# A change to a kernel

A Trainium2 kernel in Tile. Each change is traced through the code before it is run; then its result is given, and at the end why.

## The inputs

From the reference program:

~~~python
kernel_name = 'mk_gnn_preln_d4_gnn_r16_1c521f'
~~~

The reference program's inputs, by name, type and shape:

~~~text
x: float32 [3125, 256]
src: int32 [103125]
dst: int32 [103125]
edge_attr_18: float32 [103125, 18]
edge_attr_64: float32 [103125, 64]
edge_type_8: int32 [103125]
edge_weight: float32 [103125]
L0_gnn_Wqkv: float32 [256, 512]
L0_gnn_bqkv: float32 [512]
L0_gnn_Wk_rpe: float32 [18, 128]
L0_gnn_bk_rpe: float32 [128]
L0_gnn_Wq_rpe: float32 [18, 128]
L0_gnn_bq_rpe: float32 [128]
L1_gnn_Wq: float32 [256, 256]
L1_gnn_bq: float32 [256]
L1_gnn_Wk: float32 [256, 256]
L1_gnn_bk: float32 [256]
L1_gnn_Wv: float32 [256, 256]
L1_gnn_bv: float32 [256]
L1_gnn_We: float32 [64, 32]
L1_gnn_be: float32 [32]
L1_gnn_Wo: float32 [256, 256]
L1_gnn_bo: float32 [256]
L1_gnn_ln1_g: float32 [256]
L1_gnn_ln1_b: float32 [256]
L1_gnn_ln2_g: float32 [256]
L1_gnn_ln2_b: float32 [256]
L1_gnn_W1: float32 [256, 1024]
L1_gnn_b1: float32 [1024]
L1_gnn_W2: float32 [1024, 256]
L1_gnn_b2: float32 [256]
L1_gnn_alpha: float32 [1]
L1_gnn_beta: float32 [1]
L2_gnn_weight: float32 [8, 256, 256]
L2_gnn_gamma: float32 [256]
L2_gnn_beta: float32 [256]
L3_gnn_W: float32 [256, 256]
L3_gnn_attn_l: float32 [4, 64]
L3_gnn_attn_r: float32 [4, 64]
L3_gnn_bias: float32 [256]
~~~

## The kernel

This version passes the check below. Parts that the changes do not touch are left out, as marked.

~~~python
import numpy as np
import concourse.bacc as bacc
import concourse.bass as bass
import concourse.tile as tile
from concourse import mybir
from concourse.bass_utils import run_bass_kernel_spmd
F32 = mybir.dt.float32
F32R = mybir.dt.float32r
BF16 = mybir.dt.bfloat16
I32 = mybir.dt.int32
I16 = mybir.dt.int16
AF = mybir.ActivationFunctionType
OP = mybir.AluOpType
AX = mybir.AxisListType
PSUM = bass.MemoryType.PSUM
DRAM = bass.MemoryType.DRAM
N, E, D = 3125, 103125, 256
NB, B = 125, 25
CT = 34
CAP = 128 * CT
EP = E + CAP
HT = 806
HG = 269
BIG = 1.0e30
EW = 128 * 840
RW = 400
def run(steps):
    while True:
        try:
            next(steps)
        except StopIteration as e:
            return e.value
class Active:
    def __init__(self):
        self.steps = []
    def add(self, steps, first=False):
        self.steps.insert(0 if first else len(self.steps), steps)
    def advance(self):
        for a in list(self.steps):
            if next(a, 0) is not None:
                self.steps.remove(a)
class Gnn:
    def __init__(self, tc, I, O):
        self.tc, self.nc, self.I, self.O = tc, tc.nc, I, O
        self.behind = []
    def pool(self, name, bufs, space=None):
        return (self.tc.tile_pool(name=name, bufs=bufs, space=space) if space
                else self.tc.tile_pool(name=name, bufs=bufs))
    def rstd(self, pool, mv, P=NB, tag=""):
# ... lines 50 to 57 left out
        nc.vector.scalar_tensor_tensor(nm, mv[:, 0:1], -1.0, rs, op0=OP.mult, op1=OP.mult)
        return rs, nm
    def pause(self, n):
        for _ in range(n):
# ... lines 62 to 73 left out
    def transpose(self, pool, ps, x, name, gb=None, tag="tp"):
        nc = self.nc
        p = ps.tile([128, 2, NB], F32, name=tag)
        for k in range(2):
            nc.tensor.transpose(p[:, k], x[:, k * 128:(k + 1) * 128], self.ident[:NB, :NB])
        yield from self.pause(2)
        t = pool.tile([128, 2, NB], F32, name=name)
        if gb is None:
            nc.scalar.copy(t, p)
        else:
            for k in range(2):
                nc.scalar.activation(t[:, k], p[:, k], AF.Identity, scale=gb[:, 0, k:k + 1], bias=gb[:, 1, k:k + 1])
        return t
# ... lines 87 to 91 left out
    def split(self, hilo, x):
        nc = self.nc
        nc.scalar.copy(hilo[:, 0], x)
        nc.vector.tensor_sub(hilo[:, 1], x, hilo[:, 0].bitcast(F32))
    def split3(self, pool, parts, x, scale=1.0):
# ... lines 97 to 101 left out
        nc.vector.scalar_tensor_tensor(r, x, scale, parts[:, 0], op0=OP.mult, op1=OP.subtract)
        yield
        nc.scalar.copy(parts[:, 1], r)
        yield
        yield
        nc.vector.tensor_sub(parts[:, 2], r, parts[:, 1])
    def bcast_row(self, t, src):
        P, n = t.shape
        self.nc.sync.dma_start(t, bass.AP(tensor=src.tensor, offset=src.offset, ap=[[0, P], [1, n]]))
    def columns(self, pool, name, g, b):
        t = pool.tile([128, 2, 2], F32, name=name)
        self.nc.sync.dma_start(t[:, 0], g.rearrange("(k p) -> p k", p=128))
        self.nc.sync.dma_start(t[:, 1], b.rearrange("(k p) -> p k", p=128))
        return t
    def load_w(self, t, w):
        self.nc.sync.dma_start(t, w.rearrange("(k p) n -> p k n", p=128))
    def run(self, upto=4):
        tc, nc = self.tc, self.nc
# ... lines 120 to 128 stand in the diff
            with cmp.Else():
                self.l0_edges()
                self.l0_attend()
                if upto > 1:
                    self.l1()
                if upto > 2:
                    self.l2()
                if upto > 3:
                    self.l3()
                else:
                    self.nc.sync.dma_start(self.O["out"], (self.X1, self.X2, self.X3)[upto - 1])
    def constants(self):
        nc, c = self.nc, self.c
        self.iota_f = c.tile([128, 128], F32, name="iota_f")
        nc.gpsimd.iota(self.iota_f, pattern=[[1, 128]], base=0, channel_multiplier=0,
                       allow_small_or_imprecise_dtypes=True)
        self.iota_p = c.tile([128, 1], F32, name="iota_p")
        nc.gpsimd.iota(self.iota_p, pattern=[[0, 1]], base=0, channel_multiplier=1,
                       allow_small_or_imprecise_dtypes=True)
        self.iota_n = c.tile([128, B + 1], F32, name="iota_n")
        nc.gpsimd.iota(self.iota_n, pattern=[[NB, B + 1]], base=0, channel_multiplier=0,
                       allow_small_or_imprecise_dtypes=True)
        self.ident = c.tile([128, 128], F32, name="ident")
        nc.vector.tensor_scalar(self.ident, self.iota_f, self.iota_p, None, op0=OP.is_equal)
        self.identb = c.tile([128, 128], BF16, name="identb")
        nc.vector.tensor_copy(self.identb, self.ident)
        self.ones = c.tile([128, 128], F32, name="ones")
        nc.vector.memset(self.ones, 1.0)
        self.next = c.tile([128, 1], BF16, name="next")
        nc.vector.tensor_scalar_add(self.next, self.iota_p, 1.0)
        self.mhalf = c.tile([128, 1], F32, name="mhalf")
        nc.vector.memset(self.mhalf, -0.5)
        self.flag = c.tile([1, 1], I32, name="flag")
        self.xn = c.tile([NB, 2, B], F32, name="xn")
        self.rp_dst = c.tile([1, B + 1], I32, name="rp_dst")
        self.rp_src = c.tile([1, B + 1], I32, name="rp_src")
        self.S0 = c.tile([NB, B], F32, name="S0")
        self.mid = c.tile([NB, B], F32, name="mid")
        self.half = c.tile([NB, B], F32, name="half")
    def memory(self):
# ... lines 169 to 171 left out
        self.R = d.tile([EP, RW], F32, name="R")
        self.EAS = d.tile([2, 19, EW], F32, name="EAS")
        self.EPD = d.tile([B, CAP, 32], F32, name="EPD")
# ... lines 175 to 184 left out
        self.DLR = d.tile([B, CT, 128], BF16, name="DLR")
        self.LOR = d.tile([B, CT, 128], BF16, name="LOR")
        sh = [128, B, CT]
        self.srcD = d.tile(sh, I32, name="srcD")
        self.ixD = d.tile(sh, I32, name="ixD")
        self.ewD = d.tile(sh, F32, name="ewD")
        self.dlD = d.tile(sh, F32, name="dlD")
        self.hiD = d.tile(sh, BF16, name="hiD")
        self.loD = d.tile(sh, BF16, name="loD")
        self.badD = d.tile(sh, F32, name="badD")
        self.BD = d.tile([B, 2], I32, name="BD")
        self.BS = d.tile([B, 2], I32, name="BS")
        self.BASE = d.tile([B, 128], F32, name="BASE")
        self.SPAN = d.tile([B, NB, 2], F32, name="SPAN")
        self.FIRST = d.tile([HT + 1, 1], F32, name="FIRST")
    def offset(self, row, b, eng=None):
        eng = eng or self.nc.sync
        if len(self.behind) > 1 and eng is self.nc.sync:
            with self.tc.issue_after(self.behind[-2].ins):
                return eng.value_load(row[0:1, b:b + 1], min_val=0, max_val=E)
        return eng.value_load(row[0:1, b:b + 1], min_val=0, max_val=E)
    def keep(self, pool, src, dt, name):
        t = pool.tile([128, B, CT], dt, name=name)
        self.nc.sync.dma_start(t, src)
        return t
    def prologue(self, a, w, ps):
        tc, nc, I = self.tc, self.nc, self.I
        dg = a.tile([128, HT], I32, name="dg")
        nc.sync.dma_start(dg, I["dst"][:128 * HT].rearrange("(p t) -> p t", p=128))
        sg = a.tile([128, HT], I32, name="sg")
# ... lines 215 to 220 stand in the diff
        nc.vector.tensor_scalar_add(lim, self.iota_n, -0.5)
        for b in range(1, B + 1):
            if b % 2:
                j = w.tile([128, HT], BF16, name="j", bufs=1)
                nc.vector.tensor_scalar(j, dg, float(NB * b), 0.0, op0=OP.is_lt, op1=OP.add,
                                        accum_out=cnt[:, 0, b:b + 1])
            else:
                j = w.tile([128, HT], BF16, name="js", bufs=1)
                nc.scalar.activation(j, dg, AF.Sign, bias=lim[:, b:b + 1], scale=-1.0,
                                     accum_out=cnt[:, 1, b:b + 1])
        ev = cnt[:, :, 2::2]
# ... lines 232 to 295 stand in the diff
        for k, rp, bd in ((1, self.rp_dst, self.BD), (2, self.rp_src, self.BS)):
            cn = a.tile([1, B], F32, name="cn%d" % k)
            nc.vector.tensor_sub(cn, rp[:, 1:], rp[:, :B])
            nc.vector.tensor_scalar(cn, cn, CAP + 0.5, 0.0, op0=OP.is_gt, op1=OP.add,
                                    accum_out=u[:, k:k + 1])
            bi = a.tile([1, B, 2], I32, name="bi%d" % k)
            nc.vector.tensor_scalar(bi[:, :, 0], rp[:, :B], -63.5, 1.0 / 128, op0=OP.add, op1=OP.mult)
            nc.vector.tensor_scalar(bi[:, :, 1], rp[:, 1:], 63.5, 1.0 / 128, op0=OP.add, op1=OP.mult)
            if k == 1:
                nc.vector.tensor_scalar_mul(bi, bi, u[:, 3:4])
                uh = a.tile([1, 1], F32, name="uh")
# ... lines 307 to 315 stand in the diff
        ft = a.tile([3, 269], F32, name="ft")
        nc.gpsimd.iota(ft, pattern=[[128, 269]], base=0, channel_multiplier=269 * 128,
                       allow_small_or_imprecise_dtypes=True)
        nc.sync.dma_start(self.FIRST.rearrange("(p t) o -> p (t o)", p=3), ft)
        sp = a.tile([NB, B, 2], F32, name="sp")
# ... lines 321 to 376 stand in the diff
    def l0_weights(self, pool):
        self.w0 = pool.tile([128, 2, 512], F32, name="w0")
        self.load_w(self.w0, self.I["L0_gnn_Wqkv"])
        self.b0 = pool.tile([1, 512], F32, name="b0")
        self.nc.sync.dma_start(self.b0, self.I["L0_gnn_bqkv"].rearrange("(o n) -> o n", o=1))
    def l0_table(self, w, ps, b, kv2):
        nc = self.nc
        sl = slice(b * NB, (b + 1) * NB)
        x = w.tile([NB, D], F32, name="x")
        nc.sync.dma_start(x, self.I["x"][sl])
        yield from self.pause(4)
        nc.scalar.activation(x, x, AF.Relu, bias=self.xn[:, 1, b:b + 1], scale=self.xn[:, 0, b:b + 1])
        yield from self.pause(2)
        hT = yield from self.transpose(w, ps, x, "hT", tag="ep")
        yield from self.pause(2)
        p = ps.tile([NB, 512], F32, name="ep")
        nc.tensor.matmul(p, lhsT=self.ones[0:1, :NB], rhs=self.b0, start=True, stop=False)
# ... lines 394 to 397 left out
        nc.scalar.copy(kv2[:, 0], p[:, 128:])
# ... lines 399 to 404 left out
    def rows_of(self, pool, rows, b, t0, t1, name, bufs=None):
        r = pool.tile([NB, (t1 - t0) * 128], BF16, name=name, bufs=bufs)
        self.nc.sync.dma_start(r, bass.AP(tensor=rows.tensor, offset=rows.offset + (b * CT + t0) * 128,
                                          ap=[[0, NB], [1, (t1 - t0) * 128]]))
        return r
    def onehot_edges(self, eng, o, ids, t0, t1):
        n = t1 - t0
        eng.tensor_tensor(
            o, ids[:, t0:t1, None].to_broadcast([128, n, NB]),
            self.iota_f[:, None, :NB].to_broadcast([128, n, NB]), op=OP.is_equal)
        return o
    def onehot_act(self, pool, neg, t0, t1, name):
# ... lines 417 to 420 left out
        nc.scalar.activation(o, o, AF.Relu, bias=self.ones[:, 0:1], scale=-1.0)
        return o
    def l0_edges(self):
        tc, nc, I = self.tc, self.nc, self.I
        G = CT // 2
        with (self.pool("e0", 1) as c, self.pool("ew", 2) as w, self.pool("er", 3) as w3,
              self.pool("erow", 9) as rw, self.pool("eps", 2, PSUM) as ps, self.pool("eps1", 1, PSUM) as ps1,
              tc.manual_schedule()):
# ... lines 429 to 438 left out
            eas = [c.tile([128, CAP], F32R, name="eas%d" % i) for i in range(2)]
            for e in eas:
                nc.vector.tensor_copy(e.rearrange("p (a n) -> p a n", n=256),
                                      zr[:, None, :256].to_broadcast([128, 17, 256]))
# ... lines 443 to 449 left out
            nc.vector.tensor_scalar(mask, self.iota_f, self.iota_p, -2.0, op0=OP.is_le, op1=OP.mult)
# ... lines 451 to 453 left out
            lo = self.keep(c, self.loD, BF16, "lo")
            hi = self.keep(c, self.hiD, BF16, "hi")
            bad = self.keep(c, self.badD, F32, "bad")
            kvs, ohls, poss, Xs, hot, ps_, rows, m2s, active = {}, {}, {}, {}, {}, {}, {}, {}, Active()
            done = set()
            def load_ids(b):
                if b < B:
                    ohls[b] = self.rows_of(c, self.LOR, b, 0, CT, "ohl")
            def loads(b):
                v = nc.sync.value_load(self.rp_dst[0:1, b:b + 1], min_val=0, max_val=E)
                for k in range(2):
                    nc.sync.dma_start(eas[b % 2][32 * k:32 * k + 19].bitcast(F32), self.EAS[k][:, bass.ds(v, CAP)])
                    yield from self.pause(4)
            def places(b):
                ohl = ohls[b]
                for i in range(2):
                    h = slice(i * CAP // 2, (i + 1) * CAP // 2)
                    nc.vector.tensor_scalar(ohl[:, h], ohl[:, h], self.iota_p[:NB], None, op0=OP.is_equal)
                    yield
                oh = w.tile([128, B, CT], BF16, name="oh")
                nc.vector.tensor_tensor(oh, hi[:, b, None].to_broadcast([128, B, CT]), nit[:, :B], op=OP.is_equal)
                yield
                m2 = m2s[b] = c.tile([128, 2, CT, B], F32, name="m2")
                active.add(earlier(b, oh))
                ol = c.tile([128, NB, CT], BF16, name="ol")
                for i in range(5):
                    h = slice(i * B, (i + 1) * B)
                    nc.vector.tensor_tensor(ol[:, h], lo[:, b, None].to_broadcast([128, B, CT]), nit[:, h],
# ... lines 482 to 484 left out
                for g in range(2):
                    p = ps1.tile([128, 17, B], F32, name="sm", bufs=2)
                    for u in range(17):
                        t = g * 17 + u
                        nc.tensor.matmul(p[:NB, u], lhsT=ol[:, :, t], rhs=oh[:, :, t], start=True, stop=True)
# ... lines 490 to 492 left out
                    nc.scalar.copy(Xn[:, :, 1 + g * 17:18 + g * 17].rearrange("p h t -> p t h"), p[:NB])
# ... lines 494 to 497 left out
                nc.vector.tensor_tensor_scan(X.rearrange(f), keep[:NB].rearrange(f), Xn.rearrange(f), 0.0,
                                             op0=OP.mult, op1=OP.add)
                yield from self.pause(2)
                Xp = w.tile([NB, 2, B, CT + 1], BF16, name="Xs")
                nc.scalar.copy(Xp[:, 0], X)
# ... lines 503 to 505 left out
                for g in range(2):
                    p = ps1.tile([128, 17, B], F32, name="sm", bufs=2)
# ... lines 508 to 515 left out
                    nc.vector.tensor_mul(m2[:, 1, g * 17:(g + 1) * 17], p,
                                         oh[:, :, g * 17:(g + 1) * 17].rearrange("p h t -> p t h"))
# ... lines 518 to 528 left out
                poss[b] = w.tile([128, CT], I32, name="pos")
                nc.vector.tensor_add(poss[b], rk[:, 0], bad[:, b])
            def earlier(b, oh):
                ohl, m2 = ohls[b], m2s[b]
                last = None
                for t0 in range(0, CT, 4):
# ... lines 535 to 548 left out
                    q = ps1.tile([128, 17, B], F32, name="sm", bufs=2)
                    for i in range(n):
                        nc.tensor.matmul(q[:, i], lhsT=m[:, i], rhs=oh[:, :, t0 + i], start=True, stop=True)
                    last = (m2[:, 0, t0:t0 + n], q[:, :n], oh[:, :, t0:t0 + n].rearrange("p h t -> p t h"))
# ... lines 553 to 556 left out
            def features(b):
                v = nc.sync.value_load(self.rp_dst[0:1, b:b + 1], min_val=0, max_val=E)
                tiles = [(t, min(8, CT - t)) for t in range(0, CT, 8)]
                es = []
                def load(t0, n):
                    es.append(w.tile([65, n * 128], F32, name="e64", bufs=3))
                    nc.sync.dma_start(es[-1], I["ea64"][:, bass.ds(v + t0 * 128, n * 128)])
# ... lines 564 to 566 left out
                for i, (t0, n) in enumerate(tiles):
# ... lines 568 to 576 left out
                    nc.scalar.copy(ep[:, :n], p[:, :n])
                    yield
                    nc.sync.dma_start(self.EPD[b, t0 * 128:(t0 + n) * 128].rearrange("(p t) c -> p t c", p=128), ep[:, :n])
            def onehot(k, part):
                b, g = divmod(k, G)
                if g % 4 == 0:
                    n = min(8, CT - 2 * g) * 128
                    if part == 0:
                        hot[k] = self.rows_of(w3, self.DLR, b, 2 * g, 2 * g + n // 128, "ohr", 4)
# ... lines 586 to 589 left out
            def project(k, u, part):
# ... lines 591 to 594 left out
                if part == 0:
                    for h in range(2):
                        nc.tensor.matmul(p[:, u, 0:256], lhsT=eas[b % 2][:, t::CT], rhs=rp2[:, h], start=h == 0,
# ... lines 598 to 603 left out
            def row(k, part):
                if part == 0:
                    rows[k] = [rw.tile([128, 2, RW], F32, name="row")]
                    nc.scalar.copy(rows[k][0][:, :, 0:384], ps_[k][:, :, 128:512])
                elif part == 1:
                    rows[k].append(w.tile([128, 2, 128], F32, name="qk"))
                    nc.vector.tensor_mul(rows[k][1], ps_.pop(k)[:, :, 0:128], rows[k][0][:, :, 0:128])
                else:
                    nc.vector.reduce_sum(rows[k][0][:, :, 384:400],
                                         rows[k][1].rearrange("p t (h d) -> p t h d", h=16), axis=AX.X)
            def scatter(k, u):
                b, g = divmod(k, G)
                t = 2 * g + u
                i = nc.gpsimd.indirect_dma_start(
                    out=self.R, out_offset=bass.IndirectOffsetOnAxis(ap=poss[b][:, t:t + 1], axis=0),
                    in_=rows[k][0][:, u], in_offset=None, bounds_check=E - 1, oob_is_err=False)
                if k or u:
                    tc.declare_no_dep(i.ins, group="scatter", reason="the rows are distinct")
# ... lines 622 to 625 left out
            while k < K:
# ... lines 627 to 631 left out
                for i in range(3):
# ... lines 633 to 644 left out
                    active.advance()
                k += 1
    def seg_masks(self, w, ps, ids, H):
# ... lines 648 to 656 left out
        nc.scalar.copy(nf, d[:, None, 0:CT].to_broadcast([128, H, CT]))
        nb = w.tile([128, H, CT], F32, name="nb")
        nc.scalar.copy(nb, d[:, None, 1:CT + 1].to_broadcast([128, H, CT]))
        p = ps.tile([H, 2, 128], F32, name="sp")
        nc.tensor.transpose(p[:, 0], ids[:, 0:1].to_broadcast([128, H]), self.ident)
        nc.tensor.transpose(p[:, 1], ids[:, CT - 1:CT].to_broadcast([128, H]), self.ident)
        yield from self.pause(3)
        si = w.tile([H, 128, 2], F32, name="si")
        nc.scalar.copy(si, p.rearrange("h k p -> h p k"))
        si = si.rearrange("h p k -> h (p k)")
# ... lines 667 to 670 left out
        nc.vector.tensor_tensor(et, si[:, 1:], si[:, :-1], op=OP.not_equal)
# ... lines 672 to 674 left out
    def seg_shift(self, w, ps, sc, masks, H):
# ... lines 676 to 691 left out
        nc.tensor.transpose(p[:, 0], G[:, :, 0], self.ident)
        nc.tensor.transpose(p[:, 1], G[:, :, CT - 1], self.ident)
        yield from self.pause(3)
        q = w.tile([H, 128, 2], F32, name="q2")
        nc.scalar.copy(q, p.rearrange("h k p -> h p k"))
# ... lines 697 to 703 left out
        for k in range(2):
            nc.tensor.transpose(r[:, k], g2[:, k], self.ident[:H, :H])
        yield from self.pause(3)
        nc.scalar.copy(G[:, :, 0:CT:CT - 1], r.rearrange("p k h -> p h k"))
# ... lines 708 to 713 left out
    def l0_attend(self):
        tc, nc, I = self.tc, self.nc, self.I
        GS = [(t, min(t + 4, CT)) for t in range(0, CT, 4)]
        OTHER = (4, 8)
        G, K = len(GS), B * len(GS)
        with (self.pool("a1", 1) as a1, self.pool("aw", 2) as w, self.pool("ao", 4) as ohp,
              self.pool("ak", 5) as kp, self.pool("av", 19) as vp, self.pool("as", 1) as sg, self.pool("af", 1) as f,
              self.pool("aq", 3, PSUM) as pq, self.pool("ap", 1, PSUM) as ps, tc.manual_schedule()):
# ... lines 722 to 725 left out
            nc.vector.tensor_scalar_mul(nmid, self.mid, -1.0)
            blocks, ks, vs, hot, qs, ms, masks, active = {}, {}, {}, {}, {}, {}, {}, Active()
            def load(k):
                b, g = divmod(k, G)
                if g == 0:
                    v = nc.sync.value_load(self.rp_src[0:1, b:b + 1], min_val=0, max_val=E)
                    q = w.tile([NB, 3, 128], BF16, name="q", bufs=3)
                    nc.sync.dma_start(q, self.T0q[b * NB:(b + 1) * NB])
                    blocks[b] = [self.R[bass.ds(v, CAP)].rearrange("(p t) c -> p t c", p=128), q]
                win = blocks[b][0][:, GS[g][0]:GS[g][1]]
                n = GS[g][1] - GS[g][0]
                ks[k] = kp.tile([128, n, 128], F32, name="k")
                nc.sync.dma_start(ks[k], win[:, :, 0:128])
                vs[k] = vp.tile([128, n, 272], F32, name="v")
                nc.sync.dma_start(vs[k], win[:, :, 128:RW])
            def onehot(k, part):
# ... lines 742 to 747 left out
                else:
                    oht = w.tile([NB, t1 - t0, 128], BF16, name="oht", bufs=3)
                    nc.vector.tensor_scalar(oht, hot[k], self.half[:, b:b + 1], None, op0=OP.is_le)
                    hot[k] = oht
            def expand(k, u):
                b, g = divmod(k, G)
                t0, t1 = GS[g]
                if u == 0:
                    if g == 0:
                        blocks[b].append(ps.tile([128, CT], F32, name="pi"))
                    qs[k] = pq.tile([128, t1 - t0, 128], F32, name="p")
                if u < t1 - t0:
                    q, pi = blocks[b][1:3]
                    nc.tensor.matmul(pi[:, t0 + u:t0 + u + 1], lhsT=hot[k][:, u], rhs=self.next[:NB],
# ... lines 762 to 764 left out
            def score(k, part):
# ... lines 766 to 768 left out
                if part == 0:
                    ms[k] = w.tile([128, n, 128], F32, name="m")
                    nc.vector.tensor_mul(ms[k], qs.pop(k), ks.pop(k))
# ... lines 772 to 775 left out
                else:
                    if g == 0:
                        blocks[b].append(w.tile([128, 16, CT], F32, name="sc", bufs=3))
                    nc.vector.tensor_add(blocks[b][-1][:, :, t0:t1].rearrange("p h t -> p t h"), ms.pop(k),
                                         vs[k][:, :, 256:272])
            def before(b):
                yield
                pi = blocks[b][2]
                ids = w.tile([128, CT], F32, name="ids", bufs=3)
                nc.vector.tensor_scalar_add(ids, pi, -1.0)
                neg = w.tile([128, CT], F32, name="neg", bufs=3)
                nc.vector.tensor_scalar(neg, pi, -1.0, 1.0, op0=OP.mult, op1=OP.add)
                yield
                m = yield from self.seg_masks(sg, ps, ids, 16)
                masks[b] = m, ids, neg
            def rest(b):
                sc = blocks.pop(b)[-1]
                m, ids, neg = masks.pop(b)
                yield from self.seg_shift(sg, ps, sc, m, 16)
                yield
                ohs, agg, plan = {}, [], {}
                x = f.tile([NB, D], F32, name="x", bufs=3)
                nc.sync.dma_start(x, I["x"][b * NB:(b + 1) * NB])
                def early(g, u):
                    t0, t1 = GS[g]
                    v = vs[b * G + g]
                    if u == 0:
                        nc.scalar.activation(v[:, :, 256:272], sc[:, :, t0:t1].rearrange("p h t -> p t h"), AF.Exp)
                        ohs[g] = ohp.tile([128, t1 - t0, NB], F32, name="oh")
# ... lines 805 to 810 left out
                    if u == 4:
                        nc.scalar.activation(ohs[g], ohs[g], AF.Relu, bias=self.ones[:, 0:1], scale=-1.0)
                def multiply(g):
                    v = vs[b * G + g]
                    vv = v[:, :, 0:256].rearrange("p t (h d) -> p t h d", h=16)
                    nc.gpsimd.tensor_tensor(vv, vv, v[:, :, 256:272, None].to_broadcast(list(vv.shape)), op=OP.mult)
                def add(g, u):
                    t = GS[g][0] + u
                    if t == 0:
                        agg.append(ps.tile([NB, 272], F32, name="agg"))
# ... lines 821 to 823 left out
                for g in range(G):
                    at = 9 * g // 2
                    for u in range(5):
                        plan.setdefault(at + u, []).append((early, g, u))
                    plan[at + 2].append((multiply, g))
                    for u in range(4):
                        plan.setdefault(at + 8 + u, []).append((add, g, u))
# ... lines 831 to 836 left out
            while k < K or active.steps:
# ... lines 838 to 841 left out
                for i in range(5):
# ... lines 843 to 859 left out
                    active.advance()
                for d in (hot, vs):
                    d.pop(k + 2 if d is hot else k - 19, None)
                k += 1
    def l1_weights(self, pool):
        nc, I = self.nc, self.I
# ... lines 866 to 871 left out
    def l0_finish(self, w, ps, agg, sl, x=None):
        nc, I = self.nc, self.I
# ... lines 874 to 882 left out
        nc.vector.tensor_mul(o.rearrange("p (h d) -> p h d", h=16),
                             agg[:, 0:256].rearrange("p (h d) -> p h d", h=16),
                             den[:, :, None].to_broadcast([NB, 16, 16]))
# ... lines 886 to 916 left out
        nc.scalar.copy(q2[:, 0], y)
# ... lines 918 to 920 left out
    def l1(self):
        tc, nc, I = self.tc, self.nc, self.I
# ... lines 923 to 926 left out
        with (self.pool("b1", 1) as a1, self.pool("bw", 2) as w, self.pool("bo", 5) as ohp,
              self.pool("bf", 1) as f, self.pool("bs", 1) as sg,
              self.pool("bq", 3, PSUM) as pq, self.pool("bp", 1, PSUM) as ps, tc.manual_schedule()):
            src = self.keep(a1, self.srcD, I32, "src")
            ring = a1.tile([128, M, L, 264], F32, name="ring")
            flat = ring.rearrange("p m l c -> p m (l c)")
# ... lines 933 to 935 left out
            def load(b):
                ew = w.tile([128, CT], F32, name="ew", bufs=3)
                nc.sync.dma_start(ew, self.ewD[:, b])
                ids = w.tile([128, CT], F32, name="ids", bufs=3)
                nc.sync.dma_start(ids, self.dlD[:, b])
# ... lines 941 to 946 left out
                blocks[b] = ew, ids, q, ep, neg, sc
            def gather(k, u):
                m0, l0 = slot(k)
                b, g = divmod(k, G)
                nc.gpsimd.indirect_dma_start(
                    out=flat[:, m0 + u, l0 * 264:l0 * 264 + 520], out_offset=None, in_=self.T1kv,
# ... lines 953 to 986 left out
            def rest(b):
                ew, ids, _, _, neg, sc = blocks.pop(b)
# ... lines 989 to 999 left out
                def multiply(g):
                    v = vs[g]
                    vv = v[:, :, 0:D].rearrange("p t (h d) -> p t h d", h=8)
                    eng = nc.gpsimd if g % 2 else nc.vector
                    eng.tensor_tensor(vv, vv, v[:, :, D:264, None].to_broadcast([128, 2, 8, 32]), op=OP.mult)
                def add(g):
                    v, oh = vs.pop(g), ohs.pop(g)
# ... lines 1007 to 1053 left out
        nc, I = self.nc, self.I
# ... lines 1055 to 1073 left out
    def l1_finish(self, w, ps, agg, sl, wait=1):
# ... lines 1075 to 1151 left out
    def l2(self):
        tc, nc, I = self.tc, self.nc, self.I
        with (self.pool("c1", 1) as a1, self.pool("cg", 24) as gp, self.pool("coh", 3) as ohp,
              self.pool("cw", 3) as w, self.pool("cp", 2, PSUM) as ps, self.pool("cq", 1, PSUM) as pq):
            ix = self.keep(a1, self.ixD, I32, "ix")
            dl = self.keep(a1, self.dlD, F32, "dl")
            for b in range(B):
                sl = slice(b * NB, (b + 1) * NB)
                agg = ps.tile([NB, D], F32, name="agg")
                for t in range(CT):
                    if t % 17 == 0:
                        oh = ohp.tile([128, 17, NB], F32, name="oh")
# ... lines 1164 to 1174 left out
        nc, I = self.nc, self.I
# ... lines 1176 to 1233 left out
    def l3(self):
        tc, nc, I = self.tc, self.nc, self.I
        with (self.pool("d1", 1) as a1, self.pool("dg", 3) as gp, self.pool("do", 4) as ohp,
              self.pool("dw", 2) as w, self.pool("dp", 2, PSUM) as ps):
            self.l3_weights(a1)
            src = self.keep(a1, self.srcD, I32, "src")
            dl = self.keep(a1, self.dlD, F32, "dl")
            for b in range(B):
# ... lines 1242 to 1263 left out
                for t0 in range(0, CT, 2):
                    oh = ohp.tile([128, 2, NB], F32, name="oh")
# ... lines 1266 to 1287 left out
    def general(self):
        tc, nc, I = self.tc, self.nc, self.I
# ... lines 1290 to 1303 left out
        for H, dv, bounds, tile_, finish, weights in (
# ... lines 1305 to 1308 left out
            with (self.pool("g1", 1) as c, self.pool("gw", 1) as w, self.pool("gf", 1) as f,
# ... lines 1310 to 1314 left out
                with tc.For_i(0, B, 1) as b:
# ... lines 1316 to 1318 left out
                    if H:
                        mx = c.tile([NB, H], F32, name="mx")
                        nc.vector.memset(mx, -BIG)
                        with tc.For_i(t0, t1, 1) as j:
                            sc, _, oh, oht = tile_(w, ps, b, j)
                            self.g_max(w, ps, sc, oht, mx, H)
                    with tc.For_i(t0, t1, 1) as j:
                        if H:
                            sc, msg, oh, oht = tile_(w, ps, b, j)
# ... lines 1328 to 1334 left out
                        else:
                            msg, oh = tile_(w, ps, b, j)
# ... lines 1337 to 1346 left out
    def g_setup(self, c):
# ... lines 1348 to 1354 left out
        si = c.tile([16, 16, NB], F32, name="si")
        nc.gpsimd.iota(si, pattern=[[1, 16], [0, NB]], base=0, channel_multiplier=0,
                       allow_small_or_imprecise_dtypes=True)
# ... lines 1358 to 1383 left out
    def g_onehot(self, w, ps, ids):
        oh = w.tile([128, NB], F32, name="oh")
# ... lines 1386 to 1397 left out
    def g_l0_edges(self, w, ps, b, j, S):
        nc = self.nc
        ids = self.g_ids(w, b, j)
        bad = w.tile([128, 1], F32, name="bad")
        nc.vector.tensor_scalar(bad, ids, 0.0, None, op0=OP.is_lt)
        nc.vector.scalar_tensor_tensor(bad, ids, NB - 0.5, bad, op0=OP.is_gt, op1=OP.add)
        si = self.g_ints(w, 0, j, "si")
        sf = w.tile([128, 1], F32, name="sf")
        nc.vector.tensor_copy(sf, si)
        hi = w.tile([128, 1], I32, name="hi")
# ... lines 1408 to 1412 left out
        nc.vector.scalar_tensor_tensor(lo, bad, 1000.0, lo, op0=OP.mult, op1=OP.add)
        sm = w.tile([128, 1], F32, name="sm")
        nc.vector.scalar_tensor_tensor(sm, bad, 8192.0, sf, op0=OP.mult, op1=OP.add)
# ... lines 1416 to 1433 left out
        ea = w.tile([19, 128], F32, name="ea")
# ... lines 1435 to 1439 left out
        oh, oht = self.g_onehot(w, ps, ids)
# ... lines 1441 to 1450 left out
    def g_l0_tile(self, w, ps, b, j):
# ... lines 1452 to 1465 left out
        oh = w.tile([128, NB], F32, name="oh")
# ... lines 1467 to 1479 left out
    def g_l1_tile(self, w, ps, b, j):
# ... lines 1481 to 1483 left out
        ea = w.tile([65, 128], F32, name="ea")
        nc.sync.dma_start(ea, self.I["ea64"][:, bass.ds(j * 128, 128)])
        ew = w.tile([128, 1], F32, name="ew")
# ... lines 1487 to 1489 left out
        oh, oht = self.g_onehot(w, ps, ids)
# ... lines 1491 to 1501 left out
    def g_l2_tile(self, w, ps, b, j):
        nc = self.nc
        ids = self.g_ids(w, b, j)
        ix = w.tile([128, 1], I32, name="ix")
        nc.vector.scalar_tensor_tensor(ix, self.g_ints(w, 0, j, "si"), 8.0, self.g_ints(w, 2, j, "ri"),
                                       op0=OP.mult, op1=OP.add)
        return self.g_gather(w, self.T2, ix, D, D), self.g_onehot(w, ps, ids)[0]
    def g_l3_tile(self, w, ps, b, j):
# ... lines 1510 to 1512 left out
        oh, oht = self.g_onehot(w, ps, ids)
# ... lines 1514 to 1556 left out
    I = {k: nc.dram_tensor(k, v.shape, mybir.dt.from_np(v.dtype), kind="ExternalInput").ap()
         for k, v in arrays.items()}
# ... lines 1559 to 1562 left out
~~~

## The check

Each version is built for the chip and then run in the instruction-level simulator with its race detector on. The run must end, and the outputs must be finite and agree with the reference within bounds. A version can fail by a data race, a semaphore race, a deadlock, NaN or inf, wrong values, a read of memory that it has not written, or a refusal by the build. The simulator fills memory that was never written with NaN and refuses most reads of bytes that still belong to an earlier tile. Tile gives a tile its slot at its first write; tiles of one tag take their slots in the order in which the code first writes them, while other ready work may be reordered; a deadlock over slots is found when the kernel is built.

## Change 1, to the kernel above

~~~diff
--- before.py
+++ after.py
@@ -120,9 +120,9 @@
         with self.pool("const", 1) as self.c, self.pool("dram", 1, DRAM) as self.d:
             self.constants()
             self.memory()
-            with self.pool("pa", 1) as a, self.pool("pw", 2) as w, self.pool("pps", 1, PSUM) as ps:
+            with (self.pool("pa", 1) as a, self.pool("pw", 2) as w, self.pool("pps", 1, PSUM) as ps,
+                  tc.manual_schedule()):
                 self.prologue(a, w, ps)
-                self.l0_stats(a, w)
             flag = nc.values_load(self.flag[0:1, 0:1], min_val=0, max_val=1)
             with tc.If(flag > 0) as cmp:
                 self.general()
@@ -215,6 +215,10 @@
         nc.scalar.dma_start(sg, I["src"][:128 * HT].rearrange("(p t) -> p t", p=128))
         dn = a.tile([128, HT], I32, name="dn")
         nc.sync.dma_start(dn, I["dst"][1:128 * HT + 1].rearrange("(p t) -> p t", p=128))
+        sides = [self.p_features(a, w), self.l0_stats(a, w)]
+        def advance():
+            for x in sides:
+                next(x, None)
         cnt = a.tile([128, 2, B + 1], F32, name="cnt")
         nc.vector.memset(cnt, 0.0)
         lim = a.tile([128, B + 1], F32, name="lim")
@@ -232,64 +236,100 @@
         nc.vector.tensor_scalar(ev[:, 0], ev[:, 1], 0.5, HT / 2.0, op0=OP.mult, op1=OP.add)
         pr = ps.tile([1, B + 1], F32, name="pr")
         nc.tensor.matmul(pr, lhsT=self.ones[:, 0:1], rhs=cnt[:, 0], start=True, stop=True)
+        hi = a.tile([128, HT], I32, name="hi")
+        nc.vector.tensor_scalar(hi, sg, -62.0, 1.0 / NB, op0=OP.add, op1=OP.mult)
         nc.vector.tensor_copy(self.rp_dst, pr)
         sh = [128, B, CT]
         meta = a.tile([128, B, CT, 3], I32, name="meta")
         ew = a.tile(sh, F32, name="ew")
         for b in range(B):
             eng = nc.sync if b % 2 else nc.scalar
-            win = bass.ds(self.offset(self.rp_dst, b, eng), CAP)
+            win = bass.ds(eng.value_load(self.rp_dst[0:1, b:b + 1], min_val=0, max_val=E), CAP)
             eng.dma_start(meta[:, b], I["meta"][win].rearrange("(p t) k -> p t k", p=128))
             eng.dma_start(ew[:, b], I["ew"][win].rearrange("(p t) -> p t", p=128))
-        flat = "r e -> (r e)"
-        ea = I["ea18"].rearrange(flat).rearrange("(p c) -> p c", p=128)
-        eas = [self.EAS[k].rearrange(flat).rearrange("(p c) -> p c", p=128) for k in range(2)]
-        n = 19 * EW // 128 // 19
-        for j in range(19):
-            x = w.tile([128, n], F32, name="ex")
-            nc.gpsimd.dma_start(x, ea[:, j * n:(j + 1) * n])
-            y = w.tile([128, 2, n], F32R, name="ey")
-            nc.scalar.copy(y[:, 0], x)
-            nc.gpsimd.tensor_tensor(y[:, 1], x, y[:, 0].bitcast(F32), op=OP.subtract)
-            for k in range(2):
-                nc.gpsimd.dma_start(eas[k][:, j * n:(j + 1) * n], y[:, k].bitcast(F32))
-        hi = a.tile([128, HT], I32, name="hi")
-        nc.vector.tensor_scalar(hi, sg, -62.0, 1.0 / NB, op0=OP.add, op1=OP.mult)
+        z = a.tile([128, RW], F32, name="z")
+        nc.gpsimd.memset(z, 0.0)
+        nc.sync.dma_start(self.R[E:E + CAP].rearrange("(p t) c -> p t c", p=128),
+                          z[:, None].to_broadcast([128, CT, RW]))
         lo = a.tile([128, HT], BF16, name="lo")
         nc.vector.scalar_tensor_tensor(lo, hi, -float(NB), sg, op0=OP.mult, op1=OP.add)
         hf = a.tile([128, HT], BF16, name="hf")
         nc.vector.tensor_copy(hf, hi)
-        ph = ps.tile([NB, B], F32, name="ph")
         oh = a.tile([128, B, HT], BF16, name="oh")
         for k in range(B):
             nc.vector.tensor_scalar(oh[:, k], hf, float(k), None, op0=OP.is_equal)
         ol = a.tile([128, NB, HG], BF16, name="ol")
-        for t0 in range(0, HT, HG):
+        ph = ps.tile([B, NB], F32, name="ph")
+        def histogram(t0):
             n = min(HG, HT - t0)
             for k in range(NB):
                 nc.vector.tensor_scalar(ol[:, k, :n], lo[:, t0:t0 + n], float(k), None, op0=OP.is_equal)
+                if k % 8 == 7:
+                    advance()
             for t in range(t0, t0 + n):
-                nc.tensor.matmul(ph, lhsT=ol[:, :, t - t0], rhs=oh[:, :, t], start=t == 0, stop=t == HT - 1)
+                nc.tensor.matmul(ph, lhsT=oh[:, :, t], rhs=ol[:, :, t - t0], start=t == 0, stop=t == HT - 1)
+        histogram(0)
+        src, dst, rel = (meta[:, :, :, k] for k in range(3))
+        dl = a.tile(sh, F32, name="dl")
+        nc.vector.tensor_sub(dl, dst, self.iota_n[:, :B, None].to_broadcast(sh))
+        bad = a.tile(sh, F32, name="bad")
+        b2 = a.tile(sh, F32, name="b2")
+        nc.vector.tensor_scalar(b2, dl, 0.0, None, op0=OP.is_lt)
+        chi = a.tile(sh, I32, name="chi")
+        nc.vector.tensor_scalar(chi, src, -62.0, 1.0 / NB, op0=OP.add, op1=OP.mult)
+        nc.vector.scalar_tensor_tensor(bad, dl, NB - 0.5, b2, op0=OP.is_gt, op1=OP.add)
+        clo = a.tile(sh, F32, name="clo")
+        nc.vector.scalar_tensor_tensor(clo, chi, -float(NB), src, op0=OP.mult, op1=OP.add)
+        chb = a.tile(sh, BF16, name="chb")
+        nc.vector.tensor_copy(chb, chi)
+        nc.vector.scalar_tensor_tensor(clo, bad, 1000.0, clo, op0=OP.mult, op1=OP.add)
+        ix = a.tile(sh, I32, name="ix")
+        nc.vector.scalar_tensor_tensor(ix, src, 8.0, rel, op0=OP.mult, op1=OP.add)
+        clb = a.tile(sh, BF16, name="clb")
+        nc.vector.tensor_copy(clb, clo)
+        nc.vector.tensor_scalar_mul(bad, bad, float(1 << 20))
+        si = a.tile(sh, I32, name="si")
+        nc.gpsimd.tensor_copy(si, src)
+        histogram(HG)
+        for d, t in ((self.loD, clb), (self.hiD, chb), (self.badD, bad), (self.srcD, si), (self.ixD, ix),
+                     (self.ewD, ew), (self.dlD, dl)):
+            nc.sync.dma_start(d, t)
+        rows = [(t, r, b0) for b0 in range(0, B, 4) for t, r in ((clo, self.LOR), (dl, self.DLR))]
+        def more_rows(count):
+            for _ in range(count):
+                t, r, b0 = rows.pop(0)
+                n = min(4, B - b0)
+                q = w.tile([CT, 4, 128], BF16, name="r")
+                p = ps.tile([CT, 4, 128], F32, name="rows", bufs=2)
+                for i in range(n):
+                    nc.tensor.transpose(p[:, i], t[:, b0 + i], self.ident)
+                nc.scalar.copy(q[:, :n], p[:, :n])
+                nc.sync.dma_start(r[b0:b0 + n].rearrange("b t p -> t b p"), q[:, :n])
+        more_rows(8)
+        un = a.tile([128, 1], F32, name="un")
+        j = w.tile([128, HT], BF16, name="j", bufs=1)
+        nc.vector.scalar_tensor_tensor(j, dn, 0.0, dg, op0=OP.add, op1=OP.is_lt, accum_out=un)
+        histogram(2 * HG)
+        more_rows(6)
+        HT_ = a.tile([B, NB], F32, name="HT")
+        nc.vector.tensor_copy(HT_, ph)
+        ht = ps.tile([NB, B], F32, name="ht")
+        nc.tensor.transpose(ht, HT_, self.ident[:B, :B])
         H = a.tile([NB, B], F32, name="H")
-        nc.vector.tensor_copy(H, ph)
+        nc.vector.tensor_copy(H, ht)
         above = a.tile([128, 128], F32, name="above")
         nc.vector.tensor_scalar(above, self.iota_f, self.iota_p, None, op0=OP.is_gt)
         pt = ps.tile([NB, 2, B], F32, name="pt")
         nc.tensor.matmul(pt[:, 0], lhsT=above[:NB, :NB], rhs=H, start=True, stop=True)
         nc.tensor.matmul(pt[:, 1], lhsT=self.ones[:NB, :NB], rhs=H, start=True, stop=True)
+        pu = ps.tile([1, B + 1], F32, name="pr")
+        nc.tensor.matmul(pu[:, 0:1], lhsT=self.ones[:, 0:1], rhs=un, start=True, stop=True)
         inc = a.tile([NB, B + 1], F32, name="inc")
         nc.vector.memset(inc[:, 0:1], 0.0)
         nc.vector.tensor_tensor_scan(inc[:, 1:], self.ones[:NB, :B], pt[:, 1], 0.0,
                                      op0=OP.mult, op1=OP.add)
         nc.vector.tensor_add(self.S0, inc[:, :B], pt[:, 0])
         nc.vector.tensor_copy(self.rp_src, inc[0:1])
-        nc.vector.tensor_scalar(self.half, H, 0.5, -0.5, op0=OP.mult, op1=OP.add)
-        nc.vector.tensor_add(self.mid, self.half, pt[:, 0])
-        un = a.tile([128, 1], F32, name="un")
-        j = w.tile([128, HT], BF16, name="j", bufs=1)
-        nc.vector.scalar_tensor_tensor(j, dn, 0.0, dg, op0=OP.add, op1=OP.is_lt, accum_out=un)
-        pu = ps.tile([1, B + 1], F32, name="pr")
-        nc.tensor.matmul(pu[:, 0:1], lhsT=self.ones[:, 0:1], rhs=un, start=True, stop=True)
         u = a.tile([1, 4], F32, name="u")
         nc.vector.tensor_scalar(u[:, 0:1], pu[:, 0:1], 0.5, None, op0=OP.is_gt)
         nc.vector.tensor_scalar(u[:, 3:4], u[:, 0:1], -1.0, 1.0, op0=OP.mult, op1=OP.add)
@@ -307,9 +347,11 @@
                 nc.vector.tensor_scalar_mul(uh, u[:, 0:1], float(HT))
                 nc.vector.tensor_scalar_add(bi[:, :, 1], bi[:, :, 1], uh)
             nc.sync.dma_start(bd.rearrange("(o b) k -> o b k", o=1), bi)
+        nc.vector.tensor_add(u[:, 1:2], u[:, 1:2], u[:, 2:3])
         nc.vector.tensor_add(u[:, 0:1], u[:, 0:1], u[:, 1:2])
-        nc.vector.tensor_add(u[:, 0:1], u[:, 0:1], u[:, 2:3])
         nc.vector.tensor_scalar(self.flag, u[:, 0:1], 0.5, None, op0=OP.is_gt)
+        nc.vector.tensor_scalar(self.half, H, 0.5, -0.5, op0=OP.mult, op1=OP.add)
+        nc.vector.tensor_add(self.mid, self.half, pt[:, 0])
         bt = a.tile([B, 128], F32, name="bt")
         nc.gpsimd.iota(bt, pattern=[[0, 128]], base=0, channel_multiplier=NB, allow_small_or_imprecise_dtypes=True)
         nc.sync.dma_start(self.BASE, bt)
@@ -321,56 +363,44 @@
         nc.vector.tensor_add(sp[:, :, 0], inc[:, :B], self.mid)
         nc.vector.tensor_copy(sp[:, :, 1], self.half)
         nc.sync.dma_start(self.SPAN.rearrange("b p k -> p b k"), sp)
-        z = a.tile([128, RW], F32, name="z")
-        nc.vector.memset(z, 0.0)
-        for t in range(CT):
-            nc.scalar.dma_start(self.R[E + t * 128:E + (t + 1) * 128], z)
-        src, dst, rel = (meta[:, :, :, k] for k in range(3))
-        dl = a.tile(sh, F32, name="dl")
-        nc.vector.tensor_sub(dl, dst, self.iota_n[:, :B, None].to_broadcast(sh))
-        bad = a.tile(sh, F32, name="bad")
-        b2 = a.tile(sh, F32, name="b2")
-        nc.vector.tensor_scalar(b2, dl, 0.0, None, op0=OP.is_lt)
-        nc.vector.scalar_tensor_tensor(bad, dl, NB - 0.5, b2, op0=OP.is_gt, op1=OP.add)
-        chi = a.tile(sh, I32, name="chi")
-        nc.vector.tensor_scalar(chi, src, -62.0, 1.0 / NB, op0=OP.add, op1=OP.mult)
-        chb = a.tile(sh, BF16, name="chb")
-        nc.vector.tensor_copy(chb, chi)
-        clo = a.tile(sh, F32, name="clo")
-        nc.vector.scalar_tensor_tensor(clo, chi, -float(NB), src, op0=OP.mult, op1=OP.add)
-        nc.vector.scalar_tensor_tensor(clo, bad, 1000.0, clo, op0=OP.mult, op1=OP.add)
-        clb = a.tile(sh, BF16, name="clb")
-        nc.vector.tensor_copy(clb, clo)
-        nc.vector.tensor_scalar_mul(bad, bad, float(1 << 20))
-        si = a.tile(sh, I32, name="si")
-        nc.vector.tensor_copy(si, src)
-        ix = a.tile(sh, I32, name="ix")
-        nc.vector.scalar_tensor_tensor(ix, src, 8.0, rel, op0=OP.mult, op1=OP.add)
-        for d, t in ((self.srcD, si), (self.ixD, ix), (self.ewD, ew), (self.dlD, dl), (self.hiD, chb),
-                     (self.loD, clb), (self.badD, bad)):
-            nc.sync.dma_start(d, t)
-        for t, r in ((dl, self.DLR), (clo, self.LOR)):
-            for b0 in range(0, B, 4):
-                n = min(4, B - b0)
-                q = w.tile([CT, 4, 128], BF16, name="r")
-                p = ps.tile([CT, 4, 128], F32, name="pr")
-                for i in range(n):
-                    nc.tensor.transpose(p[:, i], t[:, b0 + i], self.ident)
-                nc.scalar.copy(q[:, :n], p[:, :n])
-                nc.sync.dma_start(r[b0:b0 + n].rearrange("b t p -> t b p"), q[:, :n])
+        for x in sides:
+            run(x)
+    def p_features(self, a, w):
+        nc = self.nc
+        flat = "r e -> (r e)"
+        ea = self.I["ea18"].rearrange(flat).rearrange("(p c) -> p c", p=128)
+        eas = [self.EAS[k].rearrange(flat).rearrange("(p c) -> p c", p=128) for k in range(2)]
+        J = 12
+        n = 19 * EW // 128 // J
+        ys = []
+        for j in range(J + 1):
+            if j < J:
+                ys.append(w.tile([128, 2, n], F32R, name="ey"))
+                nc.gpsimd.dma_start(ys[j][:, 1].bitcast(F32), ea[:, j * n:(j + 1) * n])
+                yield
+            if j:
+                y = ys[j - 1]
+                nc.scalar.copy(y[:, 0], y[:, 1].bitcast(F32))
+                yield
+                nc.gpsimd.tensor_tensor(y[:, 1], y[:, 1].bitcast(F32), y[:, 0].bitcast(F32), op=OP.subtract)
+                for k in range(2):
+                    nc.gpsimd.dma_start(eas[k][:, (j - 1) * n:j * n], y[:, k].bitcast(F32))
+                yield
     def l0_stats(self, a, w):
         nc = self.nc
         m = a.tile([NB, B], F32, name="xm")
         v = a.tile([NB, B], F32, name="xv")
         for b0 in range(0, B, 5):
             x = w.tile([NB, 5, D], F32, name="xs")
-            nc.sync.dma_start(x, self.I["x"][b0 * NB:(b0 + 5) * NB].rearrange("(b p) n -> p b n", p=NB))
+            nc.gpsimd.dma_start(x, self.I["x"][b0 * NB:(b0 + 5) * NB].rearrange("(b p) n -> p b n", p=NB))
+            yield
             for f, k in ((AF.Copy, 0), (AF.Square, 1)):
                 for b in range(5):
                     j = w.tile([NB, D], F32, name="xj")
                     nc.scalar.activation(j, x[:, b], f, scale=(-1.0 / D, 1.0)[k],
                                          bias=m[:, b0 + b:b0 + b + 1] if k else 0.0,
                                          accum_out=(m, v)[k][:, b0 + b:b0 + b + 1])
+                yield
         nc.vector.tensor_scalar(v, v, 1.0 / D, 1e-5, op0=OP.mult, op1=OP.add)
         nc.gpsimd.tensor_tensor(self.xn[:, 0], v, self.mhalf[:NB].to_broadcast([NB, B]), op=OP.pow)
         nc.vector.tensor_mul(self.xn[:, 1], m, self.xn[:, 0])
~~~

### Trace

1. Hunks in order.
   - `run`: the prologue pools gain `tc.manual_schedule()`; `l0_stats` is no longer called there.
   - After `dn`: generators `sides` (`p_features`, `l0_stats`) and `advance()`.
   - Main hunk: `hi` moves up; `self.offset` becomes a direct `value_load`; the EAS loop leaves; `z` is set on GpSimd and `R`'s tail is filled by one broadcast DMA; `ph` turns from `[NB, B]` to `[B, NB]`; `histogram` is called three times; window arithmetic moves between the calls; `more_rows` uses PSUM tag `rows` (bufs 2); new `HT`, `ht`; `pu` and `un` move.
   - Flag sums reassociated; `half` and `mid` move after the flag.
   - Tail: old blocks deleted, `run(x)` for each side; `p_features` with J=12 and one `ey` tile per piece; `l0_stats` yields and loads `x` by a GpSimd DMA.

2. SBUF. Tag `ex` goes, `ey` grows and `HT` is new, so bytes per partition are summed, rounded up to 32.
   - const: 512+32+128+512+256+512+32+32+32+224+128·5 = 2912.
   - `pa`: `dg,sg,dn,hi` 4·3232 = 12928; `cnt` 224; `lim` 128; `meta` 10208; `ew` 3424; `z` 1600; `lo,hf` 3264; `oh` 40320; `ol` 67264; `dl,bad,b2,chi,clo,ix,si` 7·3424 = 23968; `chb,clb` 3456. Subtotal 166784. `un` 32, `HT` 512, `H` 128, `above` 512, `inc` 128, `u` 32, `cn` 256, `bi` 448, `uh` 32, `bt` 512, `ft` 1088, `sp` 224, `xm,xv` 256. Total 170944.
   - `pw`: `j` and `js` 3264; `ey` 2·1330·4 = 10640, rounded to 10656, twice, is 21312; `r` 2048; `xs` 10240; `xj` 2048. Total 38912.
   - Sum 212768. The Trainium skill's SBUF page gives about 208 KiB usable, which is 212992. It fits, with little left. The margin is thin, and a small hidden reservation could break it, but no printed line makes one.

3. PSUM. `pr` 1, `ph` 1 (125·4 = 500 B), `rows` 2 (4·128·4 = 2048 B, exactly one bank each), `ht` 1, `pt` 1. Six of eight banks.

4. Does `ph` survive an accumulation open across the transposes? `start=t == 0` opens it in `histogram(0)` and `stop=t == HT - 1` closes it at t=805. Between come transposes into `rows`. The skill's PSUM page says a first matmul clears the bits of only its own bank and quadrants. `ph` has its own bank, and `ht`, `pt` and the second `pr` matmul follow the stop. The partial sum is safe.

5. Trips of `histogram`: t0=0 covers 0..268, t0=269 covers 269..537, t0=538 has n=268 and covers 538..805. All 806 columns occur once. The next call overwrites `ol` after the previous matmuls read it; that write-after-read is on one tile, which Tile tracks. Operands: lhsT `oh[:, :, t]` is `[128,25]`, rhs `ol[:, :, t-t0]` is `[128,125]`, giving `ph[h, l]` of `[25,125]`. `HT_` copies it, the transpose with `self.ident[:B, :B]` gives `[125,25]`, and `H` has the old orientation. Counts are small integers, so the values agree.

6. Generators. k%8==7 occurs at 7, 15, ..., 119: 15 advances a call, 45 in all. `p_features` yields 1 (j=0), 3·11, then 2 at j=12: 36. `l0_stats` yields 15 and ends on the 16th `next`. `next(x, None)` tolerates an exhausted generator, and `run(x)` resolves to the module function, whose `StopIteration` branch returns. Both sides complete.

7. Slots of `ey` with two buffers in manual order. At j=2 the load `nc.gpsimd.dma_start(ys[j][:, 1]...)` needs tile 0's slot. Tile 0's copy, subtract and two stores were issued at j=1, earlier in code. At j=11 the old tile 9 was finished at j=10. At j=12 only tile 11 is processed. Each release precedes the new first write, so no cycle appears. `xs` (2) reuses a tile two groups old; `xj`, `r` and `rows` are consumed in the trip that makes them.

8. Contents of `ey`. The load fills `y[:, 1]` as F32; ACT rounds it into `y[:, 0]`; GpSimd writes `y[:, 1] = y[:, 1] - y[:, 0]` at identical addresses, after ACT's read. Both halves are written before the stores. Columns: 19·107520/128 = 15960 = 12·1330, so all of EAS is covered. No DMA casts, since both ends are F32. GpSimd touches SBUF only.

9. Can program order alone deadlock? Each `value_load` on sync or scalar follows the Vector copy to `rp_dst`, itself after the `pr` matmul. Sync's later stores (`loD` and others) need Vector results and the `meta` loads, all earlier in code. `un` needs `dn` and `dg`, loaded at the start. No instruction waits on later code. The direct `value_load` equals the old `offset` with `behind` empty.

10. Zero tail. `z[:, None].to_broadcast([128, CT, RW])` repeats a source, which the skill's DMA page allows; destination rows `p*34+t` occur once and cover E..E+4351. Runs per engine are far below 65,535. The scatter's `bounds_check=E - 1` stays outside the tail.

11. Moved window arithmetic. `bad` uses `b2` and is used by `clo` before `tensor_scalar_mul(bad, bad, ...)`. `chi`, `src`, `rel` precede `clo`, `chb`, `ix`. `clb` copies the final `clo`. `si` is a GpSimd copy of int32 below 2^24. The seven stores come after all of them. The transposes read `clo` and `dl`, final by then.

12. `rows` has 7 starts (0..24 by 4) times 2 tables = 14 items; `more_rows(8)` and `more_rows(6)` drain exactly 14. At b0=24 n=1, and only `p[:, :1]` and `q[:, :1]` are read. No unwritten read results.

13. `pr`. The first tile is last read by `tensor_copy(self.rp_dst, pr)`; `pu` is written much later and only `pu[:, 0:1]` is read. The flag `u0 + (u1 + u2)` is the same sum; `uh` reads `u[:, 0:1]` before it changes. `half` and `mid` are written before `sp` reads them, and `pt` is not overwritten. Each Vector op takes at most one PSUM tensor (`S0`, `mid`, the scan).

14. `l0_stats` still writes `m` by accumulation before Square uses it as bias, and the tail writes `xn` on the 16th step, before `l0_table` reads it. The GpSimd load of `[125,5,256]` F32 is a plain copy. Sharing the port with Vector costs time only.

15. Weighing. No ordering, slot, bank or value fault was found. The riskiest new access is the in-place reuse of `y[:, 1]` in `p_features`. The residual risk is the thin SBUF margin. The forecast is a pass.

Verdict before the run: it passes the check (chance of passing: 82 in 100).

### Result

The version passed the check.

## Why change 1 passed

A near version produced NaN or inf:

~~~text
NonfiniteError: LOR_99 has 544000 nan elements, 100%
~~~

From that version to this one:

~~~diff
--- before.py
+++ after.py
@@ -296,6 +296,7 @@
             nc.sync.dma_start(d, t)
         rows = [(t, r, b0) for b0 in range(0, B, 4) for t, r in ((clo, self.LOR), (dl, self.DLR))]
-        def more_rows(n):
-            for t, r, b0 in rows[:n]:
+        def more_rows(count):
+            for _ in range(count):
+                t, r, b0 = rows.pop(0)
                 n = min(4, B - b0)
                 q = w.tile([CT, 4, 128], BF16, name="r")
@@ -305,5 +306,4 @@
                 nc.scalar.copy(q[:, :n], p[:, :n])
                 nc.sync.dma_start(r[b0:b0 + n].rearrange("b t p -> t b p"), q[:, :n])
-            del rows[:n]
         more_rows(8)
         un = a.tile([128, 1], F32, name="un")
~~~

The easiest place to break was the hand-drained work list. `rows` has 14 entries (7 values of `b0`, two tables), and each entry writes up to four blocks of `LOR` or `DLR`. In this version `more_rows(count)` takes each entry with `rows.pop(0)`, so the inner `n = min(4, B - b0)` cannot alter how many leave the list. The calls `more_rows(8)` and `more_rows(6)` empty it.

The near version named its parameter `n`, rebound it in the loop, and then ran `del rows[:n]`. After the first call `n` was 4, so four entries went instead of eight. The second call therefore repeated `b0` 8 and 12, reached 16, and never did 20 or 24. Blocks 20 to 24 of `LOR` and `DLR` stayed unwritten.

The count in the message fits. `rows_of(c, self.LOR, b, 0, CT, "ohl")` broadcasts one block to `NB` partitions: 125 · 34 · 128 = 544000 elements, 100% NaN. The block is likely 20, the first unwritten one; the message names `LOR` only. The deciding rule is Python name binding in the code, with the simulator's NaN fill of unwritten memory.

The kernel before the change used nested `for` loops with no list to trim, so rebinding `n` was harmless there.

On a chip. No chip run of this version is shown, and a pass in the simulator leaves that open.

The trace in hindsight. The forecast was right. Step 12 decided it: 14 entries, `more_rows(8)` and `more_rows(6)` "drain exactly 14", with `rows.pop(0)` taking one per trip. The SBUF sum (212768 against about 208 KiB), the 45 advances against 36 and 15 yields, the six banks and 15960 = 12·1330 all recount. The pass settles the build doubt of step 2. Step 15 put the in-place `ey` reuse first, whereas the near version failed in the list that step 12 had counted. No step rested on a guess, though step 2 assumed no further tiles in the left-out lines.

To carry over. When nested loops become a work list drained by several calls, expand the entries taken by each call, and check that the drain count is not a name that the loop body rebinds, so that every block of the DRAM table is written before its reader.
